# A change to a kernel

A Trainium2 kernel in Tile for eight cores. Each change is traced through the code before it is run; then its result is given, and at the end why.

## The inputs

From the reference program:

~~~python
kernel_name = 'mk_xattn_ffn_d1_seqx_r8_38d9ca'
~~~

The reference program's inputs, by name, type and shape, before any split over the cores:

~~~text
x: bfloat16 [8, 256, 256]
ctx_2048: bfloat16 [8, 1601, 256]
L0_xattn_W_fc: bfloat16 [256, 256]
L0_xattn_b_fc: bfloat16 [256]
L0_xattn_W_q: bfloat16 [256, 256]
L0_xattn_b_q: bfloat16 [256]
L0_xattn_W_k: bfloat16 [256, 256]
L0_xattn_b_k: bfloat16 [256]
L0_xattn_W_v: bfloat16 [256, 256, 1, 1]
L0_xattn_b_v: bfloat16 [256]
L0_ffn_gate_w: bfloat16 [256, 8]
L0_ffn_base_gate_up: bfloat16 [256, 1024]
L0_ffn_base_down: bfloat16 [512, 256]
L0_ffn_expert_gate_up: bfloat16 [8, 256, 1024]
L0_ffn_expert_down: bfloat16 [8, 512, 256]
~~~

## The kernel

This version passes the check below.

~~~python
import concourse.tile as tile
from concourse import bass, mybir
from concourse.masks import make_identity
F32 = mybir.dt.float32
BF = mybir.dt.bfloat16
FH = mybir.dt.float16
I32 = mybir.dt.int32
ACT = mybir.ActivationFunctionType
OP = mybir.AluOpType
AX = mybir.AxisListType
P = 128
NK = 1601
NT = 13
NP = NT * P
CH = [(0, 3), (3, 7), (7, 11), (11, 13)]
NSUB = 384
H = 16
DG = 16
E = 8
MARGIN = 65.0
FLAGS = 2 * H * P
CORES = ("core_a", "core_b", "hbm")
def input_shard_spec():
    return {"x": (CORES, None, None), "ctx_2048": (CORES, None, None)}
def ktile(j):
    return (j * P, min(P, NK - j * P))
class Kern:
    def __init__(self, tc, ins, outs):
        self.tc, self.nc, self.ins, self.out = tc, tc.nc, ins, outs[0]
    def bank(self, shape, dt):
        return self.ps["m"].tile(shape, dt, name="m")
    def warm(self, n):
        nc = self.nc
        ps = self.bank([P, 512], F32)
        for _ in range(n):
            nc.tensor.matmul(ps[:], lhsT=self.z[:, 0:P], rhs=self.z[:], start=True, stop=True)
    def load(self):
        nc, ins, sb = self.nc, self.ins, self.const
        x, ctx = ins["x"], ins["ctx_2048"]
        row = lambda n: ins[n][:].rearrange("(o f) -> o f", o=1)
        def rows(n, eng, part=1):
            t = sb.tile([part, 256], BF, name=n)
            eng.dma_start(out=t[:], in_=row(n) if part == 1 else row(n).broadcast_to([part, 256]))
            return t
        def wt(n):
            w = sb.tile([P, 2, 256], BF, name=n)
            src = ins["L0_xattn_" + n]
            nc.sync.dma_start_transpose(out=w[:], in_=src[:, :, 0, 0] if n == "W_v" else src[:, :])
            return w
        self.x = sb.tile([P, 2, 256], BF, name="x_sb")
        nc.scalar.dma_start(out=self.x[:], in_=x[0].rearrange("(t p) f -> p t f", p=P))
        self.bfr = rows("L0_xattn_b_fc", nc.gpsimd)
        self.bkr = rows("L0_xattn_b_k", nc.scalar)
        self.bqr = rows("L0_xattn_b_q", nc.scalar)
        self.cT = [sb.tile([P, 2, 512], BF, name=f"cT{a}") for a in range(4)]
        def cload(a):
            j0, j1 = CH[a]
            n = min(j1 * P, NK - 1) - j0 * P
            nc.sync.dma_start_transpose(out=self.cT[a][:, :, 0:n], in_=ctx[0, j0 * P : j0 * P + n, :])
        self.wfT = wt("W_fc")
        cload(0)
        self.wk0 = wt("W_k")
        cload(1)
        self.wq0 = wt("W_q")
        cload(2)
        cload(3)
        self.wvT = wt("W_v")
        last = NK - 1 - CH[3][0] * P
        with nc.allow_non_contiguous_dma(reason="one key row"):
            nc.scalar.dma_start(out=self.cT[3][:, :, last], in_=ctx[0, NK - 1, :].rearrange("(c p) -> p c", p=P))
        self.bfb = sb.tile([P, 256], BF, name="bfb")
        nc.sync.dma_start(out=self.bfb[:], in_=row("L0_xattn_b_fc").broadcast_to([P, 256]))
        self.bvb = rows("L0_xattn_b_v", nc.sync, P)
        self.gw = sb.tile([64, 4, E], BF, name="gw")
        nc.sync.dma_start(out=self.gw[:], in_=ins["L0_ffn_gate_w"][:, :].rearrange("(c p) e -> p c e", p=64))
        self.wgu, self.wd = [], []
        for e in range(E + 1):
            gu = ins["L0_ffn_base_gate_up"][:, :] if e == 0 else ins["L0_ffn_expert_gate_up"][e - 1]
            dn = ins["L0_ffn_base_down"][:, :] if e == 0 else ins["L0_ffn_expert_down"][e - 1]
            a = sb.tile([P, 4, 512], BF, name=f"wgu{e}")
            for half in range(2):
                nc.sync.dma_start(out=a[64 * half : 64 * half + 64], in_=gu[:, 512 * half : 512 * half + 512].rearrange("(c p) f -> p c f", p=64))
            b = sb.tile([P, 4, 256], BF, name=f"wd{e}")
            nc.sync.dma_start(out=b[:], in_=dn.rearrange("(c p) f -> p c f", p=P))
            self.wgu.append(a)
            self.wd.append(b)
    def consts(self):
        nc, sb = self.nc, self.const
        self.idb = sb.tile([P, P], BF, name="idb")
        make_identity(nc, self.idb[:])
        self.idh = sb.tile([P, P], FH, name="idh")
        nc.gpsimd.tensor_copy(out=self.idh[:], in_=self.idb[:])
        self.onec = sb.tile([P, 1], BF, name="onec")
        nc.gpsimd.memset(self.onec[:], 1.0)
        self.one = sb.tile([1, 1], BF, name="one")
        nc.vector.memset(self.one[:], 1.0)
        self.wqT = sb.tile([P, 2, H, 32], BF, name="wqT")
        self.wkT = sb.tile([P, 2, H, 32], BF, name="wkT")
        self.bpad = sb.tile([1, 2, H, 32], BF, name="bpad")
        nc.vector.memzero(self.bpad[:])
        nc.vector.memset(self.bpad[:, 0, :, 16:17], 1.0)
        self.pm = sb.tile([P, 2], F32, name="pm")
        nc.vector.memset(self.pm[:], 0.0)
        for j in range(4):
            nc.vector.memset(self.pm[32 * j : 32 * j + 32, j % 2 : j % 2 + 1], 0.25)
        nc.vector.memzero(self.wkT[:])
        nc.vector.memzero(self.wqT[:])
    def consts2(self):
        nc, sb = self.nc, self.const
        self.kT = [sb.tile([P, NP], FH, name=f"kT{g}") for g in range(4)]
        for g in range(4):
            nc.gpsimd.memset(self.kT[g][:, NK:NP], 0.0)
        self.Mp = sb.tile([P, 2, 4, 320], FH, name="Mp")
        nc.gpsimd.memzero(self.Mp[:])
        self.V = [sb.tile([P, H, 17], FH, name=f"V{j}") for j in range(NT)]
        nc.gpsimd.memset(self.V[NT - 1][:], 0.0)
        for j in range(NT):
            n = min(P, NK - j * P)
            nc.gpsimd.memset(self.V[j][:n, :, 16:17], 1.0)
    def pad(self, src, dst):
        self.nc.gpsimd.tensor_copy(out=dst[:].rearrange("p c h d -> p (c h) d")[:, :, 0:16], in_=src[:].rearrange("p c (h d) -> p (c h) d", d=16))
    def biasfc(self):
        nc, sb = self.nc, self.const
        self.bc = sb.tile([P, 10], F32, name="bc")
        ps = self.bank([P, 2], F32)
        for oc in range(2):
            nc.tensor.matmul(ps[:, oc : oc + 1], lhsT=self.bfr[:, oc * P : (oc + 1) * P], rhs=self.one[:], start=True, stop=True)
        nc.scalar.copy(self.bc[:, 8:10], ps[:])
    def biaskq(self):
        nc, sb = self.nc, self.const
        ps = self.bank([P, 8], F32)
        for k in range(2):
            for g in range(4):
                nc.tensor.matmul(ps[:, k * 4 + g : k * 4 + g + 1], lhsT=self.bpad[:, k, g * 4 : g * 4 + 4, :].rearrange("p h d -> p (h d)"), rhs=self.one[:], start=True, stop=True)
        nc.scalar.copy(self.bc[:, 0:8], ps[:])
        self.bq2 = sb.tile([P, 4], F32, name="bq2")
        nc.vector.tensor_scalar(out=self.bq2[:], in0=self.bc[:, 4:8], scalar1=self.pm[:, 1:2], scalar2=None, op0=OP.mult)
    def norm(self, srcs, outs, nm):
        nc, sb = self.nc, self.small
        n = range(len(srcs))
        mv = [sb.tile([P, 2], F32, name=f"{nm}{k}mv") for k in n]
        y = [sb.tile([P, 1], F32, name=f"{nm}{k}y") for k in n]
        t = [sb.tile([P, 1], F32, name=f"{nm}{k}t") for k in n]
        for k in n:
            nc.vector.bn_aggr(out=mv[k][:], in_=srcs[k])
        v = [mv[k][:, 1:2] for k in n]
        for k in n:
            nc.vector.tensor_scalar(out=v[k], in0=v[k], scalar1=1e-5, scalar2=256.0, op0=OP.add, op1=OP.mult)
        for k in n:
            nc.vector.tensor_scalar(out=y[k][:].bitcast(I32), in0=v[k].bitcast(I32), scalar1=-0.5, scalar2=1597463007.0, op0=OP.mult, op1=OP.add)
        for c in (3.0, 12.0):
            for k in n:
                nc.vector.scalar_tensor_tensor(out=t[k][:], in0=y[k][:], scalar=v[k], in1=y[k][:], op0=OP.mult, op1=OP.mult)
            for k in n:
                nc.vector.scalar_tensor_tensor(out=y[k][:], in0=t[k][:], scalar=c, in1=y[k][:], op0=OP.subtract, op1=OP.mult)
        for k in n:
            src, out = outs[k]
            nc.vector.tensor_scalar(out=out, in0=src, scalar1=mv[k][:, 0:1], scalar2=y[k][:, 0:1], op0=OP.subtract, op1=OP.mult)
    def norm1(self):
        nc = self.nc
        self.r = self.const.tile([P, 2, 256], FH, name="r")
        st = [self.small.tile([P, 6], F32, name=f"l1{t}st") for t in range(2)]
        for t in range(2):
            nc.vector.bn_stats(out=st[t][:], in_=self.x[:, t, :])
        self.norm([st[t][:] for t in range(2)], [(self.x[:, t, :], self.r[:, t, :]) for t in range(2)], "l1")
    def rtrans(self):
        nc = self.nc
        ps = self.bank([P, 2, 256], FH)
        for c in range(2):
            for t in range(2):
                nc.tensor.transpose(ps[:, c, t * P : (t + 1) * P], self.r[:, t, c * P : (c + 1) * P], self.idh[:])
        self.rT = self.const.tile([P, 2, 256], FH, name="rT")
        nc.vector.tensor_copy(out=self.rT[:], in_=ps[:])
    def refs(self):
        nc = self.nc
        self.refT = self.const.tile([P, 2, 256], FH, name="refT")
        for oc in range(2):
            ps = self.bank([P, 256], F32)
            for ic in range(2):
                nc.tensor.matmul(ps[:], lhsT=self.wfT[:, ic, oc * P : (oc + 1) * P], rhs=self.rT[:, ic, :], start=ic == 0, stop=ic == 1)
            self.relu("av"[oc], self.refT[:, oc, :], ps[:], oc)
    def relu(self, eng, out, in_, oc):
        nc = self.nc
        if eng == "a":
            nc.scalar.activation(out, in_, ACT.Relu, bias=self.bc[:, 8 + oc : 9 + oc])
        else:
            nc.vector.tensor_scalar(out=out, in0=in_, scalar1=self.bc[:, 8 + oc : 9 + oc], scalar2=0.0, op0=OP.add, op1=OP.max)
    def qgroup(self, g):
        nc = self.nc
        ps = self.bank([P, 256], F32)
        for c in range(2):
            nc.tensor.matmul(ps[:], lhsT=self.wqT[:, c, g * 4 : g * 4 + 4, :].rearrange("p h d -> p (h d)"), rhs=self.refT[:, c, :], start=c == 0, stop=c == 1)
        q = self.const.tile([P, 2, 2, P], FH, name=f"q0{g}")
        src = ps[:].rearrange("p (t q) -> p t q", t=2)
        nc.vector.tensor_scalar(out=q[:, :, 0, :], in0=src, scalar1=self.bc[:, 4 + g : 5 + g], scalar2=self.pm[:, 0:1], op0=OP.add, op1=OP.mult)
        nc.scalar.activation(q[:, :, 1, :], src, ACT.Identity, bias=self.bq2[:, g : g + 1], scale=self.pm[:, 1:2])
        self.q0.append(q)
    def residual(self, t):
        nc, sb = self.nc, self.const
        ps = self.bank([P, 256], F32)
        for c in range(2):
            nc.tensor.matmul(ps[:], lhsT=self.rT[:, c, t * P : (t + 1) * P], rhs=self.wfT[:, c, :], start=c == 0, stop=c == 1)
        xb = sb.tile([P, 256], F32, name=f"xb{t}")
        nc.gpsimd.tensor_add(out=xb[:], in0=self.x[:, t, :], in1=self.bvb[:])
        xr = sb.tile([P, 256], F32, name=f"xr{t}")
        nc.vector.tensor_add(out=xr[:], in0=ps[:], in1=self.bfb[:])
        nc.vector.scalar_tensor_tensor(out=xr[:], in0=xr[:], scalar=0.0, in1=xb[:], op0=OP.max, op1=OP.add)
        self.xr[t] = xr
    def sup(self, a, engs="av"):
        nc = self.nc
        j0, j1 = CH[a]
        n = min(j1 * P, NK) - j0 * P
        sT = self.const.tile([P, 2, 512], FH, name=f"supT{a}")
        ps = self.ps["aff"].tile([P, 2, 512], F32, name="aff")
        for oc in range(2):
            for ic in range(2):
                nc.tensor.matmul(ps[:, oc, :n], lhsT=self.wfT[:, ic, oc * P : (oc + 1) * P], rhs=self.cT[a][:, ic, :n], start=ic == 0, stop=ic == 1)
        for oc in range(2):
            self.relu(engs[oc], sT[:, oc, :n], ps[:, oc, :n], oc)
        self.supT.append(sT)
    def kgroup(self, a, g, act=False):
        nc = self.nc
        j0, j1 = CH[a]
        k0, n = j0 * P, min(j1 * P, NK) - j0 * P
        ps = self.bank([P, 512], F32)
        for c in range(2):
            nc.tensor.matmul(ps[:, :n], lhsT=self.wkT[:, c, g * 4 : g * 4 + 4, :].rearrange("p h d -> p (h d)"), rhs=self.supT[a][:, c, :n], start=c == 0, stop=c == 1)
        if act:
            nc.scalar.activation(self.kT[g][:, k0 : k0 + n], ps[:, :n], ACT.Identity, bias=self.bc[:, g : g + 1])
        else:
            nc.vector.tensor_scalar(out=self.kT[g][:, k0 : k0 + n], in0=ps[:, :n], scalar1=self.bc[:, g : g + 1], scalar2=None, op0=OP.add)
    def values(self, j):
        nc = self.nc
        ps = self.bank([P, 2, 256], F32)
        js = range(j, min(j + 2, NT))
        for jj in js:
            w = min(P, NK - jj * P)
            a = next(a for a in range(4) if CH[a][0] <= jj < CH[a][1])
            for c in range(2):
                nc.tensor.matmul(ps[:w, jj - j, :], lhsT=self.supT[a][:, c, (jj - CH[a][0]) * P : (jj - CH[a][0]) * P + w], rhs=self.wvT[:, c, :], start=c == 0, stop=c == 1)
        for jj in js:
            w = min(P, NK - jj * P)
            nc.vector.tensor_copy(out=self.V[jj][:w, :, 0:16], in_=ps[:w, jj - j, :].rearrange("p (h d) -> p h d", d=16))
    def maxima(self, t, g, b):
        nc = self.nc
        if b == 0:
            self.nm[t, g] = self.small.tile([P, 2, 2], F32, name="nm", bufs=4)
        nm = self.nm[t, g]
        pr = [self.bank([P, 512], F32) for r in range(2)]
        for r in range(2):
            s = slice(64 * r, 64 * r + 64)
            nc.tensor.matmul(pr[r][:, :NSUB], lhsT=self.q0[g][s, t, b, :], rhs=self.kT[g][s, :NSUB], start=True, stop=True)
        for r in range(2):
            nc.vector.tensor_reduce(out=nm[:, b, r : r + 1], in_=pr[r][:, :NSUB], axis=AX.X, op=OP.max, negate=True)
        if b == 1:
            self.setshift(t, g, MARGIN)
    def setshift(self, t, g, margin):
        self.nc.vector.tensor_scalar(out=self.Mp[:, t, g, :].rearrange("p (b x) -> p b x", b=2)[:, :, 16:128:64], in0=self.nm[t, g][:], scalar1=-margin, scalar2=None, op0=OP.add)
    def shift(self, t, g):
        nc = self.nc
        ps = self.bank([P, 2, P], FH)
        for b in range(2):
            nc.tensor.transpose(ps[:, b, :], self.Mp[:, t, g, b * P : (b + 1) * P], self.idh[:])
        qb = self.const.tile([P, 2, P], FH, name=f"qb{t}{g}")
        nc.vector.tensor_add(out=qb[:], in0=ps[:], in1=self.q0[g][:, t, :, :])
        self.qb[t, g] = qb
    def unit(self, t, g, j0):
        nc = self.nc
        if j0 == 0:
            self.pt[t, g] = self.work.tile([P, NT, 4, P], BF, name="pt", bufs=4)
        pt, qb = self.pt[t, g], self.qb[t, g]
        nj = min(2, NT - j0)
        ps = self.ps["aff"].tile([P, 2, 2, 256], F32, name="aff")
        for j in range(j0, j0 + nj):
            for r in range(2):
                s = slice(64 * r, 64 * r + 64)
                nc.tensor.matmul(ps[:, r, j - j0, :], lhsT=self.kT[g][s, j * P : (j + 1) * P], rhs=qb[s].rearrange("p b q -> p (b q)"), start=True, stop=True)
        nc.scalar.activation(pt[:, j0 : j0 + nj].rearrange("p k (r b) q -> p r k (b q)", r=2), ps[:, :, :nj, :], ACT.Exp)
    def weigh(self, t, g, part):
        nc = self.nc
        pt = self.pt[t, g]
        if part == 0:
            self.acc = [self.bank([P, 4, 17], F32) for r in range(2)]
        for j in range(0, 7) if part == 0 else range(7, NT):
            for h in range(4):
                for r in range(2):
                    s = slice(64 * r, 64 * r + 64)
                    nc.tensor.matmul(self.acc[r][:, h, :], lhsT=pt[s, j, h, :], rhs=self.V[j][s, g * 4 + h, :], start=(j == 0 and h == 0), stop=(j == NT - 1), skip_group_check=True)
    def attn(self, t, g):
        nc, acc = self.nc, self.acc
        rec = self.small.tile([P, 4], F32, name="rec", bufs=4)
        at = self.small.tile([P, 4, 17], F32, name="at", bufs=2)
        nc.vector.tensor_copy(out=at[:], in_=acc[0][:])
        nc.vector.tensor_add(out=at[:], in0=at[:], in1=acc[1][:])
        nc.gpsimd.tensor_copy(out=self.S[:, t, g * 4 : g * 4 + 4], in_=at[:, :, 16])
        nc.vector.reciprocal(out=rec[:], in_=at[:, :, 16])
        nc.vector.tensor_mul(out=at[:, :, 0:16], in0=at[:, :, 0:16], in1=rec[:].unsqueeze(2).to_broadcast([P, 4, 16]))
        nc.vector.tensor_add(out=self.x1[t][:, g * 64 : (g + 1) * 64].rearrange("p (h d) -> p h d", d=16), in0=at[:, :, 0:16], in1=self.xr[t][:, g * 64 : (g + 1) * 64].rearrange("p (h d) -> p h d", d=16))
        if g == 0:
            self.st[t] = self.small.tile([P, 4, 6], F32, name=f"l2{t}st")
        nc.vector.bn_stats(out=self.st[t][:, g, :], in_=self.x1[t][:, g * 64 : (g + 1) * 64])
    def norm2(self, t):
        nc = self.nc
        h = self.work.tile([P, 4, 2, 64], FH, name="h", bufs=2)
        self.norm([self.st[t][:]], [(self.x1[t][:].rearrange("p (c k) -> p c k", c=4).unsqueeze(2).to_broadcast([P, 4, 2, 64]), h[:])], f"l2{t}")
        self.h[t] = h
    def check(self):
        nc, sb = self.nc, self.small
        ok = sb.tile([P, 2 * H], F32, name="ok")
        ok2 = sb.tile([P, 2 * H], F32, name="ok2")
        cnt = sb.tile([P, 1], F32, name="cnt")
        cb = sb.tile([P, 1], BF, name="cb")
        s = self.S[:].rearrange("p t h -> p (t h)")
        nc.gpsimd.tensor_single_scalar(out=ok[:], in_=s, scalar=1e-30, op=OP.is_gt)
        nc.gpsimd.tensor_single_scalar(out=ok2[:], in_=s, scalar=1e33, op=OP.is_lt)
        nc.gpsimd.tensor_mul(out=ok[:], in0=ok[:], in1=ok2[:])
        nc.vector.tensor_reduce(out=cnt[:], in_=ok[:], axis=AX.X, op=OP.add)
        nc.gpsimd.tensor_copy(out=cb[:], in_=cnt[:])
        ps = self.bank([1, 1], F32)
        nc.tensor.matmul(ps[:], lhsT=cb[:], rhs=self.onec[:], start=True, stop=True)
        self.good = sb.tile([1, 1], I32, name="good")
        nc.vector.tensor_copy(out=self.good[:], in_=ps[:])
    def redo(self):
        nc = self.nc
        for t in range(2):
            for g in range(4):
                part = self.small.tile([P, 4, 4], F32, name="part", bufs=2)
                nm = self.small.tile([P, 2, 2], F32, name="nm", bufs=4)
                for b in range(2):
                    for a in range(4):
                        k0, n = CH[a][0] * P, min(CH[a][1] * P, NK) - CH[a][0] * P
                        for r in range(2):
                            s = slice(64 * r, 64 * r + 64)
                            ps = self.bank([P, 512], F32)
                            nc.tensor.matmul(ps[:, :n], lhsT=self.q0[g][s, t, b, :], rhs=self.kT[g][s, k0 : k0 + n], start=True, stop=True)
                            nc.vector.tensor_reduce(out=part[:, 2 * b + r, a : a + 1], in_=ps[:, :n], axis=AX.X, op=OP.max)
                nc.vector.tensor_reduce(out=nm[:].rearrange("p b r -> p (b r)"), in_=part[:], axis=AX.X, op=OP.max, negate=True)
                self.nm[t, g] = nm
                self.setshift(t, g, 0.0)
                self.shift(t, g)
                for j in range(0, NT, 2):
                    self.unit(t, g, j)
                self.weigh(t, g, 0)
                self.weigh(t, g, 1)
                self.attn(t, g)
            self.norm2(t)
            self.htrans(t)
            for f in self.ffn(t):
                f()
    def htrans(self, t):
        nc, h = self.nc, self.h[t]
        ps = self.bank([P, 4, P], FH)
        for c in range(4):
            nc.tensor.transpose(ps[:, c, :], h[:, c].rearrange("p a k -> p (a k)"), self.idh[:])
        hT = self.work.tile([P, 4, P], FH, name="hT", bufs=2)
        nc.vector.tensor_copy(out=hT[:], in_=ps[:])
        self.hT[t] = hT
    def logits(self, t):
        nc = self.nc
        ps = self.bank([P, E], F32)
        for c in range(4):
            nc.tensor.matmul(ps[:], lhsT=self.hT[t][0:64, c, :], rhs=self.gw[:, c, :], start=c == 0, stop=c == 3)
        self.lg[t] = self.small.tile([P, E], F32, name=f"lg{t}")
        nc.vector.tensor_copy(out=self.lg[t][:], in_=ps[:])
    def route(self, t):
        nc, sb, lg = self.nc, self.small, self.lg[t]
        m8 = sb.tile([P, 8], F32, name=f"m8{t}")
        nc.vector.max(out=m8[:], in_=lg[:])
        c = 0.5 if t == 0 else 1.0
        d = sb.tile([P, 1], F32, name=f"d{t}")
        nc.vector.tensor_sub(out=d[:], in0=m8[:, 0:1], in1=m8[:, 1:2])
        nc.scalar.activation(d[:], d[:], ACT.Tanh, scale=0.5)
        w = sb.tile([P, 2], F32, name=f"w{t}")
        nc.vector.tensor_scalar(out=w[:, 0:1], in0=d[:], scalar1=c, scalar2=None, op0=OP.mult)
        nc.vector.tensor_scalar(out=w[:, 1:2], in0=d[:], scalar1=-0.5 * c, scalar2=0.5 * c, op0=OP.mult, op1=OP.add)
        cm = sb.tile([P, E], F32, name=f"cm{t}")
        c1 = sb.tile([P, E], F32, name=f"c1{t}")
        nc.vector.tensor_scalar(out=c1[:], in0=lg[:], scalar1=m8[:, 0:1], scalar2=w[:, 0:1], op0=OP.is_ge, op1=OP.mult)
        nc.vector.tensor_scalar(out=cm[:], in0=lg[:], scalar1=m8[:, 1:2], scalar2=w[:, 1:2], op0=OP.is_ge, op1=OP.mult)
        nc.vector.tensor_add(out=cm[:], in0=cm[:], in1=c1[:])
        self.cm[t] = cm
    def gateup(self, t, e, part):
        nc = self.nc
        if part == 0:
            if t == 1:
                pp = self.ps["aff"].tile([P, 2, 4, P], F32, name="aff")
                self.pr[t, e] = (pp[:, 0], pp[:, 1])
            else:
                self.pr[t, e] = (self.bank([P, 4, P], F32)[:], self.bank([P, 4, P], F32)[:])
        pr, hT = self.pr[t, e], self.hT[t]
        for i in (2 * part, 2 * part + 1):
            for c in range(4):
                for r in range(2):
                    s = slice(64 * r, 64 * r + 64)
                    nc.tensor.matmul(pr[r][:, i, :], lhsT=self.wgu[e][s, c, i * P : (i + 1) * P], rhs=hT[s, c, :], start=c == 0, stop=c == 3)
    def silu(self, t, e):
        nc = self.nc
        gp, up = self.pr[t, e]
        th = self.work.tile([P, 4, P], FH, name="th", bufs=3)
        us = self.work.tile([P, 4, P], BF, name="us", bufs=3)
        ac = self.work.tile([P, 4, P], BF, name="ac", bufs=3)
        self.ac[t, e] = ac
        if t == 1:
            nc.scalar.activation(us[:], gp, ACT.Silu)
            nc.vector.tensor_mul(out=ac[:], in0=us[:], in1=up)
            return
        a = self.work.tile([P, 4, P], BF, name="a", bufs=3)
        nc.scalar.activation(th[:], gp, ACT.Tanh, scale=0.5)
        if e == E:
            nc.scalar.copy(us[:], up)
        else:
            nc.vector.tensor_copy(out=us[:], in_=up)
        nc.vector.scalar_tensor_tensor(out=a[:], in0=th[:], scalar=1.0, in1=gp, op0=OP.add, op1=OP.mult)
        nc.gpsimd.tensor_mul(out=ac[:], in0=a[:], in1=us[:])
    def down(self, t, e):
        nc = self.nc
        if t == 0:
            self.y = [self.bank([P, 256], F32)]
            for i in range(4):
                nc.tensor.matmul(self.y[0][:], lhsT=self.ac[t, e][:, i, :], rhs=self.wd[e][:, i, :], start=i == 0, stop=i == 3)
            return
        self.y = y = [self.bank([P, 256], F32) for r in range(2)]
        for i in range(4):
            for r in range(2):
                s = slice(64 * r, 64 * r + 64)
                nc.tensor.matmul(y[r][:], lhsT=self.ac[t, e][s, i, :], rhs=self.wd[e][s, i, :], start=i == 0, stop=i == 3)
    def add(self, t, e):
        nc, y = self.nc, self.y
        sc = (0.5 if t == 0 else 1.0) if e == 0 else self.cm[t][:, e - 1 : e]
        x1, z = self.x1[t][:], self.zt[:]
        last = self.o[:, t, :] if e == E else x1
        nc.vector.scalar_tensor_tensor(out=last if t == 0 else x1, in0=y[0][:], scalar=sc, in1=x1, op0=OP.mult, op1=OP.add)
        if t == 0:
            return
        if e == 0:
            nc.scalar.copy(z, y[1][:])
        elif e < E:
            yt = self.work.tile([P, 256], F32, name="yt", bufs=2)
            nc.scalar.activation(yt[:], y[1][:], ACT.Copy, scale=sc)
            nc.gpsimd.tensor_add(out=z, in0=z, in1=yt[:])
        else:
            nc.vector.tensor_add(out=x1, in0=x1, in1=z)
            nc.vector.scalar_tensor_tensor(out=last, in0=y[1][:], scalar=sc, in1=x1, op0=OP.mult, op1=OP.add)
    def ffn(self, t):
        L = [lambda: (self.logits(t), self.gateup(t, 0, 0)), lambda: (self.gateup(t, 0, 1), self.silu(t, 0), self.route(t))]
        for e in range(1, E + 1):
            L.append(lambda e=e: self.gateup(t, e, 0))
            L.append(lambda e=e: (self.gateup(t, e, 1), self.silu(t, e)))
            L.append(lambda e=e: (self.down(t, e - 1), self.add(t, e - 1)))
        L.append(lambda: (self.down(t, E), self.add(t, E)))
        return L
    def run(self):
        tc, nc = self.tc, self.nc
        from contextlib import ExitStack
        ET = mybir.EngineType
        with ExitStack() as es:
            self.const = es.enter_context(tc.sbuf_pool(name="const", bufs=1))
            self.work = es.enter_context(tc.sbuf_pool(name="work", bufs=2))
            self.small = es.enter_context(tc.sbuf_pool(name="small", bufs=2))
            self.ps = {n: es.enter_context(tc.psum_pool(name=n, bufs=b)) for n, b in (("aff", 2), ("m", 4))}
            sb = self.const
            self.load()
            with tc.manual_schedule(engines={ET.PE, ET.Activation}):
                self.compute()
            good = nc.values_load(self.good[0:1, 0:1], min_val=0, max_val=2 * H * P, skip_runtime_bounds_check_because="a count of 2 * H * P flags")
            with tc.If(good < FLAGS, preferred_fallthrough_block=False):
                self.redo()
            every = self.work.tile([P, NT, 4, P], BF, name="pt", bufs=4)[:].rearrange("p a b c -> p (a b c)")[:, 0:4096].rearrange("p (r f) -> p r f", r=8)
            with tc.collective(replica_groups=[list(range(8))], shared_outs=[every], sems=1) as cc:
                (recv,) = cc.sems
                cc.remote_dma_broadcast_einops(every, self.o[:].rearrange("p t f -> p (t f)"), remote_sem=recv, repeat="R p f -> S p R f")
                cc.wait_inc(recv, 16, acquire=[every])
            nc.sync.dma_start(out=self.out[:, :, :].rearrange("r (t p) f -> p r t f", p=P), in_=every.rearrange("p r (t f) -> p r t f", t=2))
    def compute(self):
        nc, sb = self.nc, self.const
        self.S = sb.tile([P, 2, H], F32, name="S")
        self.x1 = [sb.tile([P, 256], F32, name=f"x1{t}") for t in range(2)]
        self.o = sb.tile([P, 2, 256], BF, name="o")
        self.zt = sb.tile([P, 256], F32, name="zt")
        self.supT, self.q0 = [], []
        for n in ("qb", "pt", "hT", "h", "cm", "ac", "xr", "pr", "lg", "nm", "st"):
            setattr(self, n, {})
        self.z = sb.tile([P, 512], BF, name="zeros")
        nc.vector.memset(self.z[:], 0.0)
        nc.scalar.activation(sb.tile([P, 1], BF, name="first")[:], self.z[:, 0:1], ACT.Exp)
        self.warm(8)
        self.consts()
        for k, r in ((0, self.bkr), (1, self.bqr)):
            nc.gpsimd.tensor_copy(out=self.bpad[:, k, :, 0:16], in_=r[:].rearrange("p (h d) -> p h d", d=16))
        self.pad(self.wk0, self.wkT)
        self.pad(self.wq0, self.wqT)
        self.consts2()
        self.norm1()
        self.biasfc()
        self.sup(0, "aa")
        self.biaskq()
        self.warm(1)
        self.rtrans()
        self.kgroup(0, 0, True)
        self.warm(1)
        self.refs()
        self.sup(1, "av")
        self.qgroup(0)
        self.kgroup(1, 0, True)
        self.maxima(0, 0, 0)
        self.sup(2, "aa")
        self.maxima(0, 0, 1)
        self.kgroup(2, 0, True)
        self.sup(3, "aa")
        self.kgroup(0, 1, True)
        self.kgroup(3, 0, True)
        self.shift(0, 0)
        self.unit(0, 0, 0)
        self.unit(0, 0, 2)
        self.qgroup(1)
        self.unit(0, 0, 4)
        self.maxima(0, 1, 0)
        self.kgroup(1, 1)
        units = [(t, g, j) for t in range(2) for g in range(4) for j in range(0, NT, 2)]
        K = lambda a, g: lambda: self.kgroup(a, g, a in (1, 2))
        Q = lambda g: lambda: self.qgroup(g)
        MX = lambda t, g, b: lambda: self.maxima(t, g, b)
        SH = lambda t, g: lambda: self.shift(t, g)
        V = lambda j: lambda: self.values(j)
        RS = lambda t: lambda: self.residual(t)
        WA = lambda t, g: lambda: self.weigh(t, g, 0)
        WB = lambda t, g: lambda: (self.weigh(t, g, 1), self.attn(t, g))
        N2 = lambda: self.norm2(0)
        HT = lambda: self.htrans(0)
        WM = lambda n: lambda: self.warm(n)
        f0, f1 = self.ffn(0), self.ffn(1)
        side = {
            3: [MX(0, 1, 1), V(0)], 4: [V(2)], 5: [SH(0, 1), V(4)], 6: [K(0, 2)], 7: [Q(2)], 8: [MX(0, 2, 0), K(2, 1)], 9: [MX(0, 2, 1), V(6)], 10: [K(3, 1)],
            11: [K(1, 2)], 12: [SH(0, 2), V(8)], 13: [K(0, 3)], 14: [Q(3), K(2, 2)], 15: [MX(0, 3, 0), V(10)], 16: [MX(0, 3, 1), K(3, 2)], 17: [V(12), RS(0)], 18: [WA(0, 0)],
            19: [SH(0, 3), WB(0, 0)], 20: [K(1, 3)], 21: [WA(0, 1)], 22: [WB(0, 1), K(2, 3)], 23: [MX(1, 0, 0)], 24: [MX(1, 0, 1), K(3, 3)], 25: [WA(0, 2)], 26: [SH(1, 0), WB(0, 2)],
            27: [MX(1, 1, 0)], 28: [WA(0, 3)], 29: [WB(0, 3), N2], 30: [MX(1, 1, 1)], 31: [RS(1), WM(1)], 32: [SH(1, 1), WM(1)], 33: [WM(1)], 34: [WM(1)], 35: [HT, WM(1)],
            36: [MX(1, 2, 0)], 37: [MX(1, 2, 1)], 40: [SH(1, 2)],
        }
        late = f0[:6] + [WA(1, 0), WB(1, 0)] + f0[6:8] + [MX(1, 3, 0)] + f0[8:9] + [MX(1, 3, 1)] + f0[9:12] + [SH(1, 3), WA(1, 1), WB(1, 1)] + f0[12:19] + [WA(1, 2), WB(1, 2)] + f0[19:23]
        rest = f0[23:]
        k = 0
        for u in range(3, len(units)):
            self.unit(*units[u])
            for f in side.get(u, []):
                f()
            if u >= 36:
                m = (u - 35) * len(late) // 20
                for f in late[k:m]:
                    f()
                k = m
        WA(1, 3)()
        WB(1, 3)()
        self.norm2(1)
        for f in rest[:3]:
            f()
        self.warm(5)
        self.htrans(1)
        for i, f in enumerate(f1):
            if i == 1:
                rest[3]()
            if i == 9:
                self.check()
            f()
def kernel(tc, ins, outs):
    Kern(tc, ins, outs).run()
~~~

## The check

Each version is built for the chip and then run in the instruction-level simulator with its race detector on. The run must end, and the outputs must be finite and agree with the reference within bounds. A version can fail by a data race, a semaphore race, a deadlock, NaN or inf, wrong values, a read of memory that it has not written, or a refusal by the build. The simulator fills memory that was never written with NaN and refuses most reads of bytes that still belong to an earlier tile. Tile gives a tile its slot at its first write; tiles of one tag take their slots in the order in which the code first writes them, while other ready work may be reordered; a deadlock over slots is found when the kernel is built. The race detector takes semaphore waits and drains, with what follows from them, as order. Queue order serves between TensorE's matmuls and transposes, except in the row-tile case below; on another engine it does not order a compute instruction's write after an earlier compute instruction's read, whatever the distance. It also counts as data races, when nothing orders them, two engines on one PSUM bank and 32-partition quadrant, reads included; two matmuls from different row tiles of one tiling mode into one bank and quadrant; and two Pool instructions in which different Q7 cores both read or both write the same 16 partitions, the cores being counted from each operand's start partition. A wait on an engine's compute instruction covers its earlier compute instructions. Most reads of SBUF or PSUM bytes last written under another tensor's name are refused, padding included.

## Change 1, to the kernel above

~~~diff
--- before.py
+++ after.py
@@ -308,18 +308,17 @@
         nc, sb = self.nc, self.small
         ok = sb.tile([P, 2 * H], F32, name="ok")
         ok2 = sb.tile([P, 2 * H], F32, name="ok2")
-        cnt = sb.tile([P, 1], F32, name="cnt")
-        cb = sb.tile([P, 1], BF, name="cb")
+        cb = sb.tile([P, 2 * H], BF, name="cb")
         s = self.S[:].rearrange("p t h -> p (t h)")
         nc.gpsimd.tensor_single_scalar(out=ok[:], in_=s, scalar=1e-30, op=OP.is_gt)
         nc.gpsimd.tensor_single_scalar(out=ok2[:], in_=s, scalar=1e33, op=OP.is_lt)
-        nc.gpsimd.tensor_mul(out=ok[:], in0=ok[:], in1=ok2[:])
-        nc.vector.tensor_reduce(out=cnt[:], in_=ok[:], axis=AX.X, op=OP.add)
-        nc.gpsimd.tensor_copy(out=cb[:], in_=cnt[:])
-        ps = self.bank([1, 1], F32)
-        nc.tensor.matmul(ps[:], lhsT=cb[:], rhs=self.onec[:], start=True, stop=True)
+        nc.gpsimd.tensor_mul(out=cb[:], in0=ok[:], in1=ok2[:])
+        ps = self.bank([1, 2 * H], F32)
+        nc.tensor.matmul(ps[:], lhsT=self.onec[:], rhs=cb[:], start=True, stop=True)
+        tot = sb.tile([1, 1], F32, name="tot")
+        nc.vector.tensor_reduce(out=tot[:], in_=ps[:], axis=AX.X, op=OP.add)
         self.good = sb.tile([1, 1], I32, name="good")
-        nc.vector.tensor_copy(out=self.good[:], in_=ps[:])
+        nc.gpsimd.tensor_copy(out=self.good[:], in_=tot[:])
     def redo(self):
         nc = self.nc
         for t in range(2):
@@ -414,7 +413,7 @@
         nc.gpsimd.tensor_mul(out=ac[:], in0=a[:], in1=us[:])
     def down(self, t, e):
         nc = self.nc
-        if t == 0:
+        if t == 0 or e == E:
             self.y = [self.bank([P, 256], F32)]
             for i in range(4):
                 nc.tensor.matmul(self.y[0][:], lhsT=self.ac[t, e][:, i, :], rhs=self.wd[e][:, i, :], start=i == 0, stop=i == 3)
@@ -429,18 +428,17 @@
         sc = (0.5 if t == 0 else 1.0) if e == 0 else self.cm[t][:, e - 1 : e]
         x1, z = self.x1[t][:], self.zt[:]
         last = self.o[:, t, :] if e == E else x1
-        nc.vector.scalar_tensor_tensor(out=last if t == 0 else x1, in0=y[0][:], scalar=sc, in1=x1, op0=OP.mult, op1=OP.add)
-        if t == 0:
+        if t == 1 and e == E:
+            nc.gpsimd.tensor_add(out=x1, in0=x1, in1=z)
+        nc.vector.scalar_tensor_tensor(out=last, in0=y[0][:], scalar=sc, in1=x1, op0=OP.mult, op1=OP.add)
+        if t == 0 or e == E:
             return
         if e == 0:
             nc.scalar.copy(z, y[1][:])
-        elif e < E:
+        else:
             yt = self.work.tile([P, 256], F32, name="yt", bufs=2)
             nc.scalar.activation(yt[:], y[1][:], ACT.Copy, scale=sc)
             nc.gpsimd.tensor_add(out=z, in0=z, in1=yt[:])
-        else:
-            nc.vector.tensor_add(out=x1, in0=x1, in1=z)
-            nc.vector.scalar_tensor_tensor(out=last, in0=y[1][:], scalar=sc, in1=x1, op0=OP.mult, op1=OP.add)
     def ffn(self, t):
         L = [lambda: (self.logits(t), self.gateup(t, 0, 0)), lambda: (self.gateup(t, 0, 1), self.silu(t, 0), self.route(t))]
         for e in range(1, E + 1):
@@ -461,7 +459,9 @@
             sb = self.const
             self.load()
             with tc.manual_schedule(engines={ET.PE, ET.Activation}):
-                self.compute()
+                rest = self.compute()
+            with tc.manual_schedule(engines={ET.PE, ET.Activation, ET.DVE}):
+                self.tail(*rest)
             good = nc.values_load(self.good[0:1, 0:1], min_val=0, max_val=2 * H * P, skip_runtime_bounds_check_because="a count of 2 * H * P flags")
             with tc.If(good < FLAGS, preferred_fallthrough_block=False):
                 self.redo()
@@ -536,29 +536,37 @@
             27: [MX(1, 1, 0)], 28: [WA(0, 3)], 29: [WB(0, 3), N2], 30: [MX(1, 1, 1)], 31: [RS(1), WM(1)], 32: [SH(1, 1), WM(1)], 33: [WM(1)], 34: [WM(1)], 35: [HT, WM(1)],
             36: [MX(1, 2, 0)], 37: [MX(1, 2, 1)], 40: [SH(1, 2)],
         }
-        late = f0[:6] + [WA(1, 0), WB(1, 0)] + f0[6:8] + [MX(1, 3, 0)] + f0[8:9] + [MX(1, 3, 1)] + f0[9:12] + [SH(1, 3), WA(1, 1), WB(1, 1)] + f0[12:19] + [WA(1, 2), WB(1, 2)] + f0[19:23]
-        rest = f0[23:]
-        k = 0
+        T = lambda c, *fs: [(c, f) for f in fs]
+        F = [(0.75 if i > 1 and i % 3 == 1 else 0.55, f) for i, f in enumerate(f0)]
+        WW = lambda g: T(0.65, WA(1, g)) + T(0.6, WB(1, g))
+        late = F[:5] + WW(0) + F[5:8] + T(0.35, MX(1, 3, 0)) + T(0.35, MX(1, 3, 1)) + F[8:11] + T(0.3, SH(1, 3)) + WW(1) + F[11:17] + WW(2) + F[17:23] + T(0.65, WA(1, 3))
+        total = sum(c for c, _ in late)
+        k, spent = 0, 0.0
         for u in range(3, len(units)):
             self.unit(*units[u])
             for f in side.get(u, []):
                 f()
             if u >= 36:
-                m = (u - 35) * len(late) // 20
-                for f in late[k:m]:
-                    f()
-                k = m
-        WA(1, 3)()
-        WB(1, 3)()
+                while k < len(late) and spent + late[k][0] / 2 < total * (u - 35) / 19.4:
+                    spent += late[k][0]
+                    late[k][1]()
+                    k += 1
+        return f0, f1
+    def tail(self, f0, f1):
+        self.weigh(1, 3, 1)
+        self.attn(1, 3)
         self.norm2(1)
-        for f in rest[:3]:
-            f()
-        self.warm(5)
+        f0[23]()
+        f0[24]()
+        self.down(0, E - 1)
+        self.warm(3)
         self.htrans(1)
-        for i, f in enumerate(f1):
-            if i == 1:
-                rest[3]()
-            if i == 9:
+        self.add(0, E - 1)
+        f1[0]()
+        f1[1]()
+        f0[26]()
+        for i, f in enumerate(f1[2:]):
+            if i == 6:
                 self.check()
             f()
 def kernel(tc, ins, outs):
~~~

### Trace

1. The hunks in order.
 - `check`: `cnt` goes; `cb` becomes [P, 32] BF, written by gpsimd `tensor_mul`; the matmul becomes lhsT=`onec` [P,1], rhs=`cb`, out [1,32] in a bank of pool "m"; new `tot` [1,1] F32 by a vector reduce from PSUM; `good` is written by gpsimd from `tot`.
 - `down`: for t==1, e==8, one bank and a K=128 chain in place of two row-tiled banks.
 - `add`: for t==1, e==8, gpsimd adds `z` into `x1`, then one vector op writes `self.o[:, 1, :]`; the old else branch goes.
 - `run`: `compute` returns (f0, f1); `tail` runs under a second manual schedule that adds DVE.
 - Scheduling: `late` is weighted and `WA(1,3)` moves into it; `tail` reorders the rest.

2. `check` operands. `ok`, `ok2` are F32 SBUF, `cb` is BF SBUF, and the values are 0 or 1, exact in bf16. The matmul contracts over 128 partitions: stationary [128,1], moving [128,32], output [1,32]. Each column sum is at most 128, and `tot` at most 4096. `FLAGS = 2 * H * P` = 2*16*128 = 4096. The two agree. `onec` is BF like `cb` and is memset over all partitions in `consts`. `tot` is F32, so there is no low-precision accumulation. `good` is written by gpsimd from SBUF `tot`; the PSUM read is on VectorE, so the rule that GpSimd cannot touch PSUM holds. F32 to I32 of an integer is exact.

3. Are `ok`, `ok2`, `cb` safe among Pool instructions? All start at partition 0 with 128 partitions, so each core stays on its own 16. `good` is one partition on core 0, and `tot` comes from VectorE, so Tile places a wait. `S` is written by the gpsimd copy in `attn` for all (t, g) before `check`: eight writes of 4 columns fill 2*16. `attn(1,3)` runs in `tail` before `check`. Closed.

4. `good` is read by `nc.values_load`, after both manual schedules. Its writer is now Pool; Tile tracks that dependency. `redo` rewrites `x1` and others in the `If`.

5. `down(1, 8)`: lhsT `ac[1,8][:, i, :]` is [128,128] BF, rhs `wd[8][:, i, :]` is [128,256]; the output [128,256] F32 takes 1 KiB of one bank. The K=128 chain equals the sum of both halves. `self.y` has one entry, and `add` returns before it would use `y[1]`. Do matmuls of different row tiles meet in that bank? One bank, one full-height tile. The row-tiled pairs elsewhere write separate banks. Closed.

6. `add` by hand.
 - t=0, e=0..7: `last` = x1, as before; e=8: `o[:,0,:]`, return.
 - t=1, e=0: `last` is x1, then z = y[1]. The scale for e=0 is 1.0, so a plain copy is right.
 - t=1, e=1..7: x1 += sc*y0; yt = sc*y1; z += yt.
 - t=1, e=8: `x1 = x1 + z` on Pool, then o = sc*y + x1.
 The final sum has every term once. Pool operands x1 and z are SBUF F32. The vector op that reads x1 waits on Pool by Tile's tracking, and the Pool add waits on the vector write of e=7. Closed.

7. Is `redo` still consistent? It calls `self.ffn(t)` in the list's own order, with `down` and `add` paired in one lambda, and uses the same `add`. `self.acc` is set in `weigh(…,0)`. x1 is rebuilt by `attn` and z by e=0. It fits.

8. The length of `f0`: 2 + 8*3 + 1 = 27, indices 0..26. Index 2+3(e-1) is gateup part 0 of e, the next is part 1 and silu, the next down/add of e-1. Index 23 is gateup(0,8,0), 24 is part 1 with silu(8), 25 is down/add of 7, 26 down/add of 8. `tail` runs 23, 24, `down(0, 7)`, `add(0, 7)`, then 26. All 27 run once: `late` holds F[:5], F[5:8], F[8:11], F[11:17], F[17:23].

9. Does `self.y` survive between `down(0,7)` and `add(0,7)`? Between lie `warm(3)` and `htrans(1)`, neither of which sets `self.y`. Bank slots in "m" (4): after `down` (y), warm takes one, the htrans transpose takes one, then `add` reads y. Then `f1[0]`: logits takes one. y's slot is held until `add(0,7)` reads it; if slots are given in order, it is reused only four allocations later: warm, htrans, logits, then `down(0,8)`, which comes after `add(0,7)`. No cycle.

10. `acc` and the bank order in `late`. `weigh(…,0)` takes two "m" tiles that live until `attn`. WW places WA and WB adjacent, so nothing comes between for groups 0..2 within `late`; but side functions and `unit` may fall between. `unit` uses "aff". Side 40 `SH(1,2)` takes one "m" tile and releases it at its vector add; 36 and 37 take two each. Could these land between WA and WB, with acc holding two? Two free slots remain, and a maxima takes two and frees them. Fits if slots are taken by any free one; in a rotating order a third reuse would wait on acc.

11. WA(1,3) is last in `late`, then `tail` opens with `weigh(1,3,1)`. WA(1,3) handles j 0..6 of pt[1,3]; units (1,3,0..6) must be traced before. That is u=49..55 (7 units per (t,g); (1,3) is index 7, u=49..55). Total: T weights. F: i>1 with i%3==1 are 4,7,10,13,16,19,22 (7 of F[:23]) at 0.75, 16 at 0.55: 5.25+8.8=14.05. WW: 3*1.25=3.75. MX 0.7, SH 0.3, WA 0.65. Total 19.45.

12. Does the loop finish? At u=55 the bound is 19.45*20/19.4 = 20.05; the last item starts at spent 18.8 plus 0.325 = 19.125, below. It first passes where (u-35) > 19.08, so u=55. By then units 49..52 (j 0,2,4,6) are traced. Good.

13. WA(1,g) needs its units. (1,0) is u=28..34, (1,1) 35..41, (1,2) 42..48. WW(0) follows F[:5] (2.95): bound near 3.3, u≈39. WW(1) comes after F[:5] 2.95, WW 1.25, F[5:8] 1.85, MX 0.7, F[8:11] 1.85, SH 0.3 = 8.9; u-35≈9.2, u=45 after 41. WW(2): +1.25+F[11:17] 3.7=13.85; u≈50 after 48. SH(1,3) at 8.6: midpoint 8.75, u=44, before 49. MX(1,3) at 6.05 to 6.75, u=42, before it.

14. Other sides: HT(0) at u=35 precedes `f0[0]` at 36. N2 at 29. SH(1,2) at u=40 precedes unit 42, and MX(1,2) at 36/37. `nm` bufs=4 and `pt` bufs=4: pt of (1,3) reuses (0,3), whose weigh ran at 28/29. `Mp` is by (t,g). `qb` likewise.

15. Step 10's open point: does a side land between WA and WB of WW(0)? WA(1,0) starts at 2.95, mid 3.275, u-35>3.27 gives u=39; WB mid 3.9, u-35>3.89 also gives u=39. Both run at u=39, before SH(1,2) at 40. WW(1): WA mid 9.225 gives >9.20, u=45; WB mid 9.85 gives >9.82, u=45. WW(2): 14.175 gives >14.14, u=50; 14.8 gives >14.76, u=50. WA(1,3) to tail: nothing but the weigh. Closed.

16. gateup t=0 takes two "m" banks across part 0 and part 1. With WW between F[4] and F[5]: F[4] is down/add(0), gateup(1) complete at F[3]. WW(1) after F[10]: i=10 is down(2). WW(2) after F[16]; complete. MX after F[7], SH after F[10]. Sides 36 and 37 during gateup(0): pr holds two, MX two more; part 0 `F[0]` mid 0.275 and `F[1]` mid 0.825, both at u=36. F[2] mid 1.375 gives >1.37, u=37, F[3] mid 1.925 gives >1.92, u=37. Closed. SH(1,2) at 40 falls after F[5]? F[5] mid 4.475 gives >4.46, u=40, after the side. Fine.

17. DVE in `tail` is in written order. Does any vector instruction wait on a later one? `attn`, `norm2`, silu(0,8), the hT copy, `add(0,7)`, lg, silu(1,0), route(1) with Tanh on ACT between, `f0[26]`: down(0,8) needs ac(0,8). PE, ACT and DVE orders are one program order, each datum produced earlier; slot waits point to earlier readers. `check` at i=6 is f1[8], after f1[7]; its reduce waits on Pool and PE, all earlier. No cycle. With "aff" bufs=2, gateup(1,e) waits for silu(1,e-2), earlier.

18. `gateup(1,0,0)` in f1[0] reads hT[1], copied in `htrans(1)`, earlier. In `down(1,e)` two banks for e<8: f1[4] down/add pair. `check` takes one. Fits.

19. No fault is found. Space shrinks or grows by under 100 bytes per partition. The riskiest new access is the y bank held over `warm(3)` and `htrans(1)` in `tail`, closed by `self.add(0, E - 1)` before `f0[26]`. The forecast is that it passes.

Verdict before the run: it passes the check (chance of passing: 84 in 100).

### Result

The version passed the check.

## Why change 1 passed

A near version deadlocked:

~~~text
concourse.bass_interp.DeadlockException: Deadlock detected!
Tile m_1562 (needed by I-1563, InstMatmult from kernel.py::263) is waiting for a slot of tag 'm' (without tag= or offset=, a tile's tag is its name) of pool 'm' (bufs=4); all of that tag's slots are held by m_1480, m_1481, m_1498, m_1499.
If the tiles on a line above must be live at the same time, raise bufs= for their tag or give some of them another tag.
Core 0, ins I-1564, InstMatmult from kernel.py::263 deadlocked waiting for instruction I-1563, InstMatmult from kernel.py::263 to start in instruction I-1564
[cut]
~~~

From that version to this one:

~~~diff
--- before.py
+++ after.py
@@ -540,5 +540,5 @@
         F = [(0.75 if i > 1 and i % 3 == 1 else 0.55, f) for i, f in enumerate(f0)]
         WW = lambda g: T(0.65, WA(1, g)) + T(0.6, WB(1, g))
-        late = F[:4] + F[4:6] + T(0.65, WA(1, 0)) + T(0.6, WB(1, 0)) + F[6:8] + T(0.35, MX(1, 3, 0)) + F[8:9] + T(0.35, MX(1, 3, 1)) + F[9:12] + T(0.3, SH(1, 3)) + WW(1) + F[12:18] + WW(2) + F[18:23] + T(0.65, WA(1, 3))
+        late = F[:5] + WW(0) + F[5:8] + T(0.35, MX(1, 3, 0)) + T(0.35, MX(1, 3, 1)) + F[8:11] + T(0.3, SH(1, 3)) + WW(1) + F[11:17] + WW(2) + F[17:23] + T(0.65, WA(1, 3))
         total = sum(c for c, _ in late)
         k, spent = 0, 0.0
~~~

The fragile place is the interleaving in `compute`. Pool "m" has four slots, and `PE` runs in written order. `gateup(0, e, 0)` takes two banks that live until its second part and `silu`; `weigh(t, g, 0)` takes two more that live until `attn`. Between them they fill the tag, so a third request placed before either pair's releasing work can never start.

The near version put `WA(1, 0)` after `F[:6]`, so index 5, `gateup(0, 2, 0)`, was already open. By the loop's weights `WA(1, 0)` has midpoint 3.825 and runs at u=39, while `WB(1, 0)` has midpoint 4.45 and waits for u=40, where `side` first runs `SH(1, 2)`. Its transposes then need a bank. The message places the waiting tile at line 263, the transpose in `shift`, and names four tiles held in two adjacent pairs. The numbers identify them: `m_1480` and `m_1498` are 18 apart, which is one pair and the 16 matmuls of `gateup(0, 2, 0)`, and between `m_1499` and `m_1562` lie the 56 matmuls of `WA(1, 0)` and the six names of the unit at u=40. They are the `gateup(0, 2)` and `acc` pairs. Both are freed only by later `PE` work.

`late = F[:5] + WW(0)` keeps it right: `WA(1, 0)` and `WB(1, 0)` have midpoints 3.275 and 3.9, below the u=39 bound of 4.01, and index 5 starts only after the side at u=40. The rule, that a waiting tile needs a free slot of its tag, comes from the message and the code. The build finds this deadlock, so no program reaches a chip.

The trace in hindsight. The forecast was right. Step 11 gives too wide a range: `weigh(1, 3, 0)` needs only the units u=49..52, as step 12 has it, and not all of u=49..55. 

Steps 15 and 16 decided it. Step 15 places both halves of `WW(0)` at u=39, before `SH(1, 2)` at 40; step 16 notes that every `WW` block starts with no `gateup` half open and that index 5 comes after that side. The recounted midpoints 3.275, 3.9 and 4.475 agree with the code.

Step 15 settles step 10's doubt about a side landing between the two halves of a `weigh` in `late`: none does. Step 19 named the `y` bank as the riskiest access, while the near run shows the bank order of `late` to be the narrower place. Step 9's claim that slots are given in order rested on a guess about the builder.

To carry over. When a manually ordered engine's work is re-spaced, recompute at which trip each piece lands, and count the slots of the shared PSUM tag held by every open pair at each inserted request. Here a two-bank `gateup` half and a two-bank `weigh` left none of four for a shift.
